# A change to a kernel

A Trainium2 kernel in Tile for eight cores. Each change is traced through the code before it is run; then its result is given, and at the end why.

## The inputs

From the reference program:

~~~python
kernel_name = 'mk_adaln_d1_jaxref_r4_f00bca'
~~~

The reference program's inputs, by name, type and shape, before any split over the cores:

~~~text
L0_attn_x: bfloat16 [4, 1024, 256]
L0_attn_rms_scale: bfloat16 [256]
L0_attn_split_scale: bfloat16 [256]
L0_attn_W_K: bfloat16 [256, 512]
L0_attn_W_ugg: bfloat16 [256, 1536]
L0_attn_W_out: bfloat16 [512, 256]
L0_ffn_Wg: bfloat16 [256, 8]
L0_ffn_bg: bfloat16 [8]
L0_ffn_W1: bfloat16 [8, 256, 1024]
L0_ffn_b1: bfloat16 [8, 1024]
L0_ffn_W2: bfloat16 [8, 1024, 256]
L0_ffn_b2: bfloat16 [8, 256]
L0_c: bfloat16 [4, 256]
L0_wmod: bfloat16 [256, 1536]
~~~

## The kernel

This version passes the check below.

~~~python
import concourse.bass as bass
import concourse.tile as tile
from concourse import mybir
from concourse.libnrt import (
    PhysicalAddress,
    get_dma_mask_from_physical,
    logical_to_physical_core_id,
)
from concourse.masks import make_identity
AF = mybir.ActivationFunctionType
ALU = mybir.AluOpType
BF = mybir.dt.bfloat16
F32 = mybir.dt.float32
U32 = mybir.dt.uint32
ET = mybir.EngineType
P = 128
T = 4
D = 256
NE = 8
GROUPS = [(0, 2), (2, 1), (3, 1)]
def input_shard_spec():
    return {
        "L0_attn_x": (("core_a", "core_b"), "hbm", None),
        "L0_c": (("core_a", "core_b"), None),
    }
def _route(arm, src_rank, dst_rank):
    base = arm.logical - arm.logical % 8
    s = logical_to_physical_core_id(base + src_rank, arm.node_id_4)
    d = logical_to_physical_core_id(base + dst_rank, arm.node_id_4)
    pa = PhysicalAddress.from_phys(d)
    return pa.pnc, pa.rid, get_dma_mask_from_physical(s, d)
def kernel(tc: tile.TileContext, ins: dict, outs: list) -> None:
    nc = tc.nc
    out = outs[0]
    chip = [list(range(8))]
    with (
        tc.tile_pool(name="sb", bufs=1) as sb,
        tc.tile_pool(name="wk", bufs=3) as wk,
        tc.tile_pool(name="ps", bufs=8, space=bass.MemoryType.PSUM) as psp,
    ):
        def bank(shape, dt=F32):
            return psp.tile(shape, dt, name="bank", tag="bank")
        cin = sb.tile([P, 4], F32, name="cin")
        allr = sb.tile([P, 8, T, D], BF, name="allr")
        nc.gpsimd.memset(cin[:], 0.0)
        cB = sb.tile([P, D], BF, name="cB")
        nc.scalar.dma_start(out=cB[:], in_=ins["L0_c"][0:1, :].to_broadcast([P, D]))
        x = sb.tile([P, T, D], BF, name="x")
        xv = ins["L0_attn_x"][0].rearrange("(t p) d -> p t d", p=P)
        nc.sync.dma_start(out=x[:, 0:2], in_=xv[:, 0:2])
        nc.sync.dma_start(out=x[:, 2:4], in_=xv[:, 2:4])
        wmod = sb.tile([P, 2, 6 * D], BF, name="wmod")
        wmv = ins["L0_wmod"][:, :].rearrange("(k p) n -> p k n", p=P)
        nc.scalar.dma_start(out=wmod[:, :, 0:512], in_=wmv[:, :, 0:512])
        stg = sb.tile([72, P], BF, name="stg")
        nc.gpsimd.memset(stg[:], 0.0)
        nc.gpsimd.dma_start(out=stg[0:64, :], in_=ins["L0_ffn_b1"][:, :].rearrange("e (j p) -> (e j) p", p=P))
        nc.gpsimd.dma_start(out=stg[64:66, :], in_=ins["L0_attn_rms_scale"][:].rearrange("(k p) -> k p", p=P))
        nc.gpsimd.dma_start(out=stg[66:68, :], in_=ins["L0_attn_split_scale"][:].rearrange("(k p) -> k p", p=P))
        watt = sb.tile([P, 2, 2048], BF, name="watt")
        nc.sync.dma_start(out=watt[:, :, 0:512], in_=ins["L0_attn_W_K"][:, :].rearrange("(k p) n -> p k n", p=P))
        nc.sync.dma_start(out=watt[:, :, 512:2048], in_=ins["L0_attn_W_ugg"][:, :].rearrange("(k p) n -> p k n", p=P))
        nc.sync.dma_start(out=wmod[:, :, 512:1536], in_=wmv[:, :, 512:1536])
        wout = sb.tile([P, 4, D], BF, name="wout")
        nc.sync.dma_start(out=wout[:], in_=ins["L0_attn_W_out"][:, :].rearrange("(k p) n -> p k n", p=P))
        wg = sb.tile([P, 2, NE], BF, name="wg")
        nc.gpsimd.dma_start(out=wg[:], in_=ins["L0_ffn_Wg"][:, :].rearrange("(k p) n -> p k n", p=P))
        bgB = sb.tile([P, NE], BF, name="bgB")
        nc.gpsimd.dma_start(out=bgB[:], in_=ins["L0_ffn_bg"][:].unsqueeze(0).to_broadcast([P, NE]))
        b2 = sb.tile([NE, D], BF, name="b2")
        nc.gpsimd.dma_start(out=b2[:], in_=ins["L0_ffn_b2"][:, :])
        w1 = [sb.tile([P, 2, 1024], BF, name=f"w1_{e}") for e in range(NE)]
        w2 = [sb.tile([P, 8, D], BF, name=f"w2_{e}") for e in range(NE)]
        for e in range(NE):
            nc.sync.dma_start(out=w1[e][:], in_=ins["L0_ffn_W1"][e].rearrange("(k p) f -> p k f", p=P))
            nc.sync.dma_start(out=w2[e][:], in_=ins["L0_ffn_W2"][e].rearrange("(k p) f -> p k f", p=P))
        ident = sb.tile([P, P], BF, name="ident")
        make_identity(nc, ident[:])
        mhalf = sb.tile([P, 4], F32, name="mhalf")
        nc.vector.memset(mhalf[:], -0.5)
        phalf = sb.tile([P, 4], F32, name="phalf")
        nc.vector.memset(phalf[:], 0.5)
        iota8 = sb.tile([P, NE], F32, name="iota8")
        for e in range(NE):
            nc.vector.memset(iota8[:, e : e + 1], float(e))
        Kt = [sb.tile([P, 513], F32, name=f"Kt{j}") for j in range(4)]
        for j in range(4):
            nc.gpsimd.memset(Kt[j][:, 0:1], 1.0)
        sg = sb.tile([P, D], BF, name="sg")
        nc.scalar.activation(sg[:], cB[:], AF.Sigmoid)
        sc = sb.tile([P, D], BF, name="sc")
        nc.vector.tensor_tensor(sc[:], cB[:], sg[:], op=ALU.mult)
        pt = bank([P, 2, P], BF)
        for k in range(2):
            nc.tensor.transpose(pt[:, k], sc[:, k * P : (k + 1) * P], ident[:])
        scT = sb.tile([P, 2, P], BF, name="scT")
        nc.vector.tensor_copy(scT[:], pt[:])
        def modrow(g):
            m = bank([P, 512])
            for k in range(2):
                nc.tensor.matmul(m[:], lhsT=scT[:, k], rhs=wmod[:, k, g * 512 : (g + 1) * 512], start=k == 0, stop=k == 1)
            return m
        saB = sb.tile([P, D], BF, name="saB")
        caB = sb.tile([P, D], BF, name="caB")
        m0 = modrow(0)
        nc.vector.tensor_copy(saB[:], m0[:, 0:D])
        nc.vector.tensor_scalar_add(caB[:], m0[:, D : 2 * D], 1.0)
        ptc = bank([P, 72], BF)
        nc.tensor.transpose(ptc[:], stg[:], ident[0:72, 0:72])
        cols = sb.tile([P, 72], F32, name="cols")
        nc.vector.tensor_copy(cols[:], ptc[:])
        ccol = sb.tile([P, 2], F32, name="ccol")
        nc.vector.tensor_tensor(ccol[:], cols[:, 64:66], cols[:, 66:68], op=ALU.mult)
        h = sb.tile([P, T, D], BF, name="h")
        xnT = sb.tile([P, 2, 512], BF, name="xnT")
        ptx = [bank([P, 512], BF) for _ in range(2)]
        def ln_stats(src_tiles, n):
            mv = wk.tile([P, n, 2], F32, name="mv")
            for i, s in enumerate(src_tiles):
                st = wk.tile([P, 6], F32, name="st")
                nc.vector.bn_stats(st[:], s)
                nc.vector.bn_aggr(mv[:, i], st[:])
            ve = wk.tile([P, n], F32, name="ve")
            nc.vector.tensor_scalar_add(ve[:], mv[:, :, 1], 1e-5)
            rs = wk.tile([P, n], F32, name="rs")
            nc.gpsimd.tensor_tensor(rs[:], ve[:], mhalf[:, 0:n], op=ALU.pow)
            return mv, rs
        for hp in range(2):
            ts = [2 * hp, 2 * hp + 1]
            mv, rs = ln_stats([x[:, t] for t in ts], 2)
            ss = wk.tile([P, 2], F32, name="ss")
            for i, t in enumerate(ts):
                xa = wk.tile([P, D], F32, name="xa")
                nc.vector.scalar_tensor_tensor(xa[:], x[:, t], mv[:, i, 0:1], caB[:], op0=ALU.subtract, op1=ALU.mult)
                nc.vector.scalar_tensor_tensor(h[:, t], xa[:], rs[:, i : i + 1], saB[:], op0=ALU.mult, op1=ALU.add)
                junk = wk.tile([P, D], BF, name="junk")
                nc.scalar.activation(junk[:], h[:, t], AF.Square, scale=1.0 / 16.0, accum_out=ss[:, i : i + 1])
            nrm = wk.tile([P, 2], F32, name="nrm")
            nc.gpsimd.tensor_tensor(nrm[:], ss[:], phalf[:, 0:2], op=ALU.pow)
            ne = wk.tile([P, 2], F32, name="ne")
            nc.vector.tensor_scalar_add(ne[:], nrm[:], 1e-8)
            rn = wk.tile([P, 2], F32, name="rn")
            nc.vector.reciprocal(rn[:], ne[:])
            for i, t in enumerate(ts):
                xn = wk.tile([P, D], BF, name="xn")
                nc.vector.tensor_scalar_mul(xn[:], h[:, t], rn[:, i : i + 1])
                for k in range(2):
                    nc.tensor.transpose(ptx[k][:, t * P : (t + 1) * P], xn[:, k * P : (k + 1) * P], ident[:])
        nc.vector.tensor_scalar_mul(xnT[:, 0], ptx[0][:], ccol[:, 0:1])
        nc.scalar.activation(xnT[:, 1], ptx[1][:], AF.Copy, scale=ccol[:, 1:2])
        o = [sb.tile([P, 512], BF, name=f"o{j}") for j in range(4)]
        ogs = [sb.tile([P, 512], BF, name=f"og{j}") for j in range(4)]
        us = [sb.tile([P, 512], BF, name=f"u{j}") for j in range(4)]
        gos = [sb.tile([P, 512], BF, name=f"go{j}") for j in range(4)]
        carry = sb.tile([P, 4], F32, name="carry")
        def proj(col):
            m = bank([P, 512])
            for k in range(2):
                nc.tensor.matmul(m[:], lhsT=watt[:, k, col : col + P], rhs=xnT[:, k], start=k == 0, stop=k == 1)
            return m
        for j in range(4):
            pk = proj(j * P)
            nc.scalar.activation(Kt[j][:, 1:513], pk[:], AF.Sigmoid)
            omk = wk.tile([P, 512], BF, name="omk")
            nc.scalar.activation(omk[:], pk[:], AF.Sigmoid, scale=-1.0)
            pg = proj(1024 + j * P)
            sgi = wk.tile([P, 512], BF, name="sgi")
            nc.scalar.activation(sgi[:], pg[:], AF.Sigmoid)
            pu = proj(512 + j * P)
            g2 = wk.tile([P, 512], BF, name="g2")
            nc.vector.tensor_tensor(g2[:], omk[:], sgi[:], op=ALU.mult)
            nc.vector.tensor_tensor(us[j][:], pu[:], g2[:], op=ALU.mult)
        for j in range(4):
            po = proj(1536 + j * P)
            nc.scalar.activation(gos[j][:], po[:], AF.Sigmoid)
        def clamp(dst, src):
            s1 = wk.tile([P, D], F32, name="s1")
            nc.vector.tensor_scalar(s1[:], src, 0.0, 0.5, op0=ALU.is_ge, op1=ALU.subtract)
            a1 = wk.tile([P, D], F32, name="a1")
            nc.scalar.activation(a1[:], src, AF.Abs, scale=2.0)
            nc.vector.scalar_tensor_tensor(dst, a1[:], 0.5, s1[:], op0=ALU.max, op1=ALU.mult)
        gaB = sb.tile([P, D], F32, name="gaB")
        gbB = sb.tile([P, D], F32, name="gbB")
        sbB = sb.tile([P, D], BF, name="sbB")
        cbB = sb.tile([P, D], BF, name="cbB")
        m1 = modrow(1)
        clamp(gaB[:], m1[:, 0:D])
        nc.vector.tensor_copy(sbB[:], m1[:, D : 2 * D])
        m2 = modrow(2)
        nc.vector.tensor_scalar_add(cbB[:], m2[:, 0:D], 1.0)
        clamp(gbB[:], m2[:, D : 2 * D])
        woutg = sb.tile([P, 4, D], BF, name="woutg")
        for j in range(4):
            nc.gpsimd.tensor_tensor(woutg[:, j], wout[:, j], gaB[:], op=ALU.mult)
        x2 = sb.tile([P, T, D], F32, name="x2")
        for t in range(T):
            nc.gpsimd.tensor_tensor(x2[:, t], h[:, t], gaB[:], op=ALU.mult)
            nc.gpsimd.tensor_tensor(x2[:, t], x2[:, t], x[:, t], op=ALU.add)
        with tc.collective(replica_groups=chip, shared_outs=[cin[:], allr[:]], sems=1 + len(GROUPS)) as cc:
            for arm in tc.SwitchCoreId([ET.Pool]):
                if arm.logical % 2 == 1:
                    _, _, m = _route(arm, arm.logical % 8 - 1, arm.logical % 8)
                    cc.wait_inc(cc.sems[0], bin(m).count("1"), acquire=[cin[:]])
            for j in range(4):
                nc.vector.tensor_tensor_scan(o[j][:], Kt[j][:, 0:512], us[j][:], cin[:, j : j + 1], op0=ALU.mult, op1=ALU.add)
                nc.vector.tensor_tensor(carry[:, j : j + 1], Kt[j][:, 512:513], o[j][:, 511:512], op=ALU.mult)
                nc.vector.tensor_tensor(ogs[j][:], o[j][:], gos[j][:], op=ALU.mult)
            for arm in tc.SwitchCoreId([ET.Pool]):
                r = arm.logical % 8
                if r % 2 == 0:
                    pid, rid, m = _route(arm, r, r + 1)
                    cc.remote_dma(cin[:], carry[:], remote_sem=cc.sems[0], pid=pid, routing_id=rid, dma_engine_mask=m)
            h2T = sb.tile([P, 2, 512], BF, name="h2T")
            acc = [sb.tile([P, D], F32, name=f"acc{t}") for t in range(T)]
            cw = [sb.tile([P, NE], F32, name=f"cw{t}") for t in range(T)]
            for t in range(T):
                py = bank([P, D])
                for j in range(4):
                    nc.tensor.matmul(py[:], lhsT=ogs[j][:, t * P : (t + 1) * P], rhs=woutg[:, j], start=j == 0, stop=j == 3)
                nc.vector.tensor_tensor(x2[:, t], x2[:, t], py[:], op=ALU.add)
                mv, rs = ln_stats([x2[:, t]], 1)
                xa = wk.tile([P, D], F32, name="xa")
                nc.vector.scalar_tensor_tensor(xa[:], x2[:, t], mv[:, 0, 0:1], cbB[:], op0=ALU.subtract, op1=ALU.mult)
                h2 = wk.tile([P, D], BF, name="h2")
                nc.vector.scalar_tensor_tensor(h2[:], xa[:], rs[:, 0:1], sbB[:], op0=ALU.mult, op1=ALU.add)
                pth = bank([P, 2, P], BF)
                for k in range(2):
                    nc.tensor.transpose(pth[:, k], h2[:, k * P : (k + 1) * P], ident[:])
                nc.scalar.activation(h2T[:, :, t * P : (t + 1) * P], pth[:], AF.Copy)
            for t in range(T):
                pl = bank([P, NE])
                for k in range(2):
                    nc.tensor.matmul(pl[:], lhsT=h2T[:, k, t * P : (t + 1) * P], rhs=wg[:, k], start=k == 0, stop=k == 1)
                lg = wk.tile([P, NE], F32, name="lg")
                nc.vector.tensor_tensor(lg[:], pl[:], bgB[:], op=ALU.add)
                v8 = wk.tile([P, 8], F32, name="v8")
                i8 = wk.tile([P, 8], U32, name="i8")
                nc.vector.max_with_indices(v8[:], i8[:], lg[:])
                f8 = wk.tile([P, 2], F32, name="f8")
                nc.vector.tensor_copy(f8[:], i8[:, 0:2])
                dl = wk.tile([P, 8], F32, name="dl")
                nc.vector.tensor_scalar(dl[:], v8[:], v8[:, 0:1], None, op0=ALU.subtract)
                sp = wk.tile([P, 8], F32, name="sp")
                sn = wk.tile([P, 8], F32, name="sn")
                nc.scalar.activation(sp[:], dl[:], AF.Sigmoid)
                nc.scalar.activation(sn[:], dl[:], AF.Sigmoid, scale=-1.0)
                rsn = wk.tile([P, 8], F32, name="rsn")
                nc.vector.reciprocal(rsn[:], sn[:])
                ex = wk.tile([P, 8], F32, name="ex")
                nc.vector.tensor_tensor(ex[:], sp[:], rsn[:], op=ALU.mult)
                z = wk.tile([P, 1], F32, name="z")
                nc.vector.reduce_sum(z[:], ex[:], axis=mybir.AxisListType.X)
                s2 = wk.tile([P, 1], F32, name="s2")
                nc.vector.tensor_tensor(s2[:], ex[:, 0:1], ex[:, 1:2], op=ALU.add)
                dn = wk.tile([P, 1], F32, name="dn")
                nc.vector.scalar_tensor_tensor(dn[:], z[:], 1e-8, s2[:], op0=ALU.mult, op1=ALU.add)
                rd = wk.tile([P, 1], F32, name="rd")
                nc.vector.reciprocal(rd[:], dn[:])
                w12 = wk.tile([P, 2], F32, name="w12")
                nc.vector.tensor_scalar_mul(w12[:], ex[:, 0:2], rd[:, 0:1])
                oh = wk.tile([P, NE], F32, name="oh")
                nc.vector.tensor_scalar(oh[:], iota8[:], f8[:, 0:1], w12[:, 0:1], op0=ALU.is_equal, op1=ALU.mult)
                oh2 = wk.tile([P, NE], F32, name="oh2")
                nc.vector.tensor_scalar(oh2[:], iota8[:], f8[:, 1:2], w12[:, 1:2], op0=ALU.is_equal, op1=ALU.mult)
                nc.vector.tensor_tensor(cw[t][:], oh[:], oh2[:], op=ALU.add)
                cwb = wk.tile([P, NE], BF, name="cwb")
                nc.vector.tensor_copy(cwb[:], cw[t][:])
                pcw = bank([NE, P], BF)
                nc.tensor.transpose(pcw[:], cwb[:], ident[:])
                cwT = wk.tile([NE, P], BF, name="cwT")
                nc.vector.tensor_copy(cwT[:], pcw[:])
                pb = bank([P, D])
                nc.tensor.matmul(pb[:], lhsT=cwT[:], rhs=b2[:], start=True, stop=True)
                nc.vector.tensor_copy(acc[t][:], pb[:])
            res = [sb.tile([P, n, D], BF, name=f"res{g}") for g, (_, n) in enumerate(GROUPS)]
            units = [(g, e) for g in range(len(GROUPS)) for e in range(NE)]
            hTs = {}
            def ffn1(g, e):
                t0, n = GROUPS[g]
                G = n * P
                hT = wk.tile([P, 8, 256], BF, name="hT")
                per = 512 // G
                for f0 in range(0, 8, per):
                    pf = bank([P, per, G])
                    for i in range(per):
                        f = f0 + i
                        for k in range(2):
                            nc.tensor.matmul(pf[:, i], lhsT=w1[e][:, k, f * P : (f + 1) * P], rhs=h2T[:, k, t0 * P : t0 * P + G], start=k == 0, stop=k == 1)
                    for i in range(per):
                        f = f0 + i
                        nc.scalar.activation(hT[:, f, 0:G], pf[:, i], AF.Gelu_apprx_tanh, bias=cols[:, e * 8 + f : e * 8 + f + 1])
                hTs[g, e] = hT
            def ffn2(g, e):
                t0, n = GROUPS[g]
                hT = hTs.pop((g, e))
                for i in range(n):
                    t = t0 + i
                    py = bank([P, D])
                    for f in range(8):
                        nc.tensor.matmul(py[:], lhsT=hT[:, f, i * P : (i + 1) * P], rhs=w2[e][:, f], start=f == 0, stop=f == 7)
                    nc.vector.scalar_tensor_tensor(acc[t][:], py[:], cw[t][:, e : e + 1], acc[t][:], op0=ALU.mult, op1=ALU.add)
            def finish(g):
                t0, n = GROUPS[g]
                for i in range(n):
                    t = t0 + i
                    fo = wk.tile([P, D], F32, name="fo")
                    nc.vector.tensor_tensor(fo[:], acc[t][:], gbB[:], op=ALU.mult)
                    nc.vector.tensor_tensor(res[g][:, i], fo[:], x2[:, t], op=ALU.add)
                for arm in tc.SwitchCoreId([ET.Pool]):
                    r = arm.logical % 8
                    if r == 0:
                        tot = sum(bin(_route(arm, q, 0)[2]).count("1") for q in range(1, 8))
                        cc.wait_inc(cc.sems[1 + g], tot, acquire=[allr[:, :, t0 : t0 + n]])
                    else:
                        pid, rid, m = _route(arm, r, 0)
                        cc.remote_dma(allr[:, r, t0 : t0 + n], res[g][:], remote_sem=cc.sems[1 + g], pid=pid, routing_id=rid, dma_engine_mask=m)
                for arm in tc.SwitchCoreId([ET.SP]):
                    if arm.logical % 8 == 0:
                        ov = out[:, :, :].rearrange("b (h t p) d -> p (b h) t d", h=2, p=P)
                        nc.sync.dma_start(out=ov[:, 0, t0 : t0 + n], in_=res[g][:])
                        for t in range(t0, t0 + n):
                            nc.sync.dma_start(out=ov[:, 1:8, t], in_=allr[:, 1:8, t])
            prev = None
            for u in units:
                ffn1(*u)
                if prev is not None:
                    ffn2(*prev)
                    if prev[1] == NE - 1:
                        finish(prev[0])
                prev = u
            ffn2(*prev)
            finish(prev[0])
~~~

## The check

Each version is built for the chip and then run in the instruction-level simulator with its race detector on. The run must end, and the outputs must be finite and agree with the reference within bounds. A version can fail by a data race, a semaphore race, a deadlock, NaN or inf, wrong values, a read of memory that it has not written, or a refusal by the build. The simulator fills memory that was never written with NaN and refuses most reads of bytes that still belong to an earlier tile. Tile gives a tile its slot at its first write; tiles of one tag take their slots in the order in which the code first writes them, while other ready work may be reordered; a deadlock over slots is found when the kernel is built.

## Change 1, to the kernel above

~~~diff
--- before.py
+++ after.py
@@ -17,7 +17,7 @@
 T = 4
 D = 256
 NE = 8
-GROUPS = [(0, 2), (2, 1), (3, 1)]
+GROUPS = [(0, 2), (2, 2)]
 def input_shard_spec():
     return {
         "L0_attn_x": (("core_a", "core_b"), "hbm", None),
@@ -40,238 +40,314 @@
     ):
         def bank(shape, dt=F32):
             return psp.tile(shape, dt, name="bank", tag="bank")
-        cin = sb.tile([P, 4], F32, name="cin")
+        cins = [sb.tile([P, 1], F32, name=f"cin{j}") for j in range(4)]
         allr = sb.tile([P, 8, T, D], BF, name="allr")
-        nc.gpsimd.memset(cin[:], 0.0)
-        cB = sb.tile([P, D], BF, name="cB")
-        nc.scalar.dma_start(out=cB[:], in_=ins["L0_c"][0:1, :].to_broadcast([P, D]))
+        for j in range(4):
+            nc.vector.memset(cins[j][:], 0.0)
+        cT = sb.tile([P, 2], BF, name="cT")
+        nc.scalar.dma_start(out=cT[:], in_=ins["L0_c"][0, :].rearrange("(k p) -> p k", p=P))
         x = sb.tile([P, T, D], BF, name="x")
         xv = ins["L0_attn_x"][0].rearrange("(t p) d -> p t d", p=P)
-        nc.sync.dma_start(out=x[:, 0:2], in_=xv[:, 0:2])
-        nc.sync.dma_start(out=x[:, 2:4], in_=xv[:, 2:4])
         wmod = sb.tile([P, 2, 6 * D], BF, name="wmod")
         wmv = ins["L0_wmod"][:, :].rearrange("(k p) n -> p k n", p=P)
+        nc.sync.dma_start(out=x[:, 0:2], in_=xv[:, 0:2])
         nc.scalar.dma_start(out=wmod[:, :, 0:512], in_=wmv[:, :, 0:512])
-        stg = sb.tile([72, P], BF, name="stg")
-        nc.gpsimd.memset(stg[:], 0.0)
-        nc.gpsimd.dma_start(out=stg[0:64, :], in_=ins["L0_ffn_b1"][:, :].rearrange("e (j p) -> (e j) p", p=P))
+        nc.sync.dma_start(out=x[:, 2:4], in_=xv[:, 2:4])
+        ident = sb.tile([P, P], BF, name="ident")
+        make_identity(nc, ident[:])
+        stg = sb.tile([68, P], BF, name="stg")
         nc.gpsimd.dma_start(out=stg[64:66, :], in_=ins["L0_attn_rms_scale"][:].rearrange("(k p) -> k p", p=P))
         nc.gpsimd.dma_start(out=stg[66:68, :], in_=ins["L0_attn_split_scale"][:].rearrange("(k p) -> k p", p=P))
-        watt = sb.tile([P, 2, 2048], BF, name="watt")
-        nc.sync.dma_start(out=watt[:, :, 0:512], in_=ins["L0_attn_W_K"][:, :].rearrange("(k p) n -> p k n", p=P))
-        nc.sync.dma_start(out=watt[:, :, 512:2048], in_=ins["L0_attn_W_ugg"][:, :].rearrange("(k p) n -> p k n", p=P))
-        nc.sync.dma_start(out=wmod[:, :, 512:1536], in_=wmv[:, :, 512:1536])
+        nc.scalar.dma_start(out=stg[0:64, :], in_=ins["L0_ffn_b1"][:, :].rearrange("e (j p) -> (e j) p", p=P))
+        wk_ = [sb.tile([P, 2, 512], BF, name=f"watt{i}") for i in range(4)]
+        uggv = ins["L0_attn_W_ugg"][:, :].rearrange("(k p) n -> p k n", p=P)
+        nc.sync.dma_start(out=wk_[0][:], in_=ins["L0_attn_W_K"][:, :].rearrange("(k p) n -> p k n", p=P))
+        nc.sync.dma_start(out=wk_[2][:], in_=uggv[:, :, 512:1024])
+        nc.sync.dma_start(out=wk_[1][:], in_=uggv[:, :, 0:512])
+        wmod2 = sb.tile([P, 2, 1024], BF, name="wmod2")
+        nc.sync.dma_start(out=wmod2[:], in_=wmv[:, :, 512:1536])
+        nc.sync.dma_start(out=wk_[3][:], in_=uggv[:, :, 1024:1536])
         wout = sb.tile([P, 4, D], BF, name="wout")
         nc.sync.dma_start(out=wout[:], in_=ins["L0_attn_W_out"][:, :].rearrange("(k p) n -> p k n", p=P))
         wg = sb.tile([P, 2, NE], BF, name="wg")
-        nc.gpsimd.dma_start(out=wg[:], in_=ins["L0_ffn_Wg"][:, :].rearrange("(k p) n -> p k n", p=P))
+        nc.sync.dma_start(out=wg[:], in_=ins["L0_ffn_Wg"][:, :].rearrange("(k p) n -> p k n", p=P))
         bgB = sb.tile([P, NE], BF, name="bgB")
-        nc.gpsimd.dma_start(out=bgB[:], in_=ins["L0_ffn_bg"][:].unsqueeze(0).to_broadcast([P, NE]))
+        nc.sync.dma_start(out=bgB[:], in_=ins["L0_ffn_bg"][:].unsqueeze(0).to_broadcast([P, NE]))
         b2 = sb.tile([NE, D], BF, name="b2")
-        nc.gpsimd.dma_start(out=b2[:], in_=ins["L0_ffn_b2"][:, :])
+        nc.sync.dma_start(out=b2[:], in_=ins["L0_ffn_b2"][:, :])
         w1 = [sb.tile([P, 2, 1024], BF, name=f"w1_{e}") for e in range(NE)]
         w2 = [sb.tile([P, 8, D], BF, name=f"w2_{e}") for e in range(NE)]
         for e in range(NE):
             nc.sync.dma_start(out=w1[e][:], in_=ins["L0_ffn_W1"][e].rearrange("(k p) f -> p k f", p=P))
             nc.sync.dma_start(out=w2[e][:], in_=ins["L0_ffn_W2"][e].rearrange("(k p) f -> p k f", p=P))
-        ident = sb.tile([P, P], BF, name="ident")
-        make_identity(nc, ident[:])
+        order = tc.manual_schedule(engines={ET.PE, ET.Activation, ET.DVE, ET.Pool})
+        order.__enter__()
         mhalf = sb.tile([P, 4], F32, name="mhalf")
         nc.vector.memset(mhalf[:], -0.5)
         phalf = sb.tile([P, 4], F32, name="phalf")
         nc.vector.memset(phalf[:], 0.5)
-        iota8 = sb.tile([P, NE], F32, name="iota8")
+        iota8 = sb.tile([P, T, NE], F32, name="iota8")
         for e in range(NE):
-            nc.vector.memset(iota8[:, e : e + 1], float(e))
+            nc.vector.memset(iota8[:, :, e : e + 1], float(e))
         Kt = [sb.tile([P, 513], F32, name=f"Kt{j}") for j in range(4)]
         for j in range(4):
-            nc.gpsimd.memset(Kt[j][:, 0:1], 1.0)
-        sg = sb.tile([P, D], BF, name="sg")
-        nc.scalar.activation(sg[:], cB[:], AF.Sigmoid)
-        sc = sb.tile([P, D], BF, name="sc")
-        nc.vector.tensor_tensor(sc[:], cB[:], sg[:], op=ALU.mult)
-        pt = bank([P, 2, P], BF)
+            nc.vector.memset(Kt[j][:, 0:1], 1.0)
+        wz = sb.tile([P, 512], BF, name="wz")
+        nc.vector.memset(wz[:], 0.0)
+        def warm(n):
+            pw = bank([P, 512])
+            for _ in range(n):
+                nc.tensor.matmul(pw[:], lhsT=wz[:, 0:P], rhs=wz[:], start=True, stop=True)
+        warm(8)
+        sg = sb.tile([P, 2], F32, name="sg")
+        nc.scalar.activation(sg[:], cT[:], AF.Sigmoid)
+        sc = sb.tile([P, 2], F32, name="sc")
+        hi = sb.tile([P, 2, P], BF, name="hi")
+        lo = sb.tile([P, 2, P], BF, name="lo")
+        slo = sb.tile([P, 2], F32, name="slo")
+        mvs = [wk.tile([P, 2, 2], F32, name=f"mv{hp}") for hp in range(2)]
+        rss = [wk.tile([P, 2], F32, name=f"rs{hp}") for hp in range(2)]
+        def stats(hp, srcs):
+            for i, s in enumerate(srcs):
+                st = wk.tile([P, 6], F32, name="st")
+                nc.vector.bn_stats(st[:], s)
+                nc.vector.bn_aggr(mvs[hp][:, i], st[:])
+            ve = wk.tile([P, 2], F32, name="ve")
+            nc.vector.tensor_scalar_add(ve[:], mvs[hp][:, :, 1], 1e-5)
+            nc.gpsimd.tensor_tensor(rss[hp][:], ve[:], mhalf[:, 0:2], op=ALU.pow)
+        stats(0, [x[:, 0], x[:, 1]])
+        nc.vector.tensor_tensor(sc[:], cT[:], sg[:], op=ALU.mult)
+        nc.vector.tensor_copy(hi[:], sc[:].unsqueeze(2).to_broadcast([P, 2, P]))
+        m0 = bank([P, 512])
         for k in range(2):
-            nc.tensor.transpose(pt[:, k], sc[:, k * P : (k + 1) * P], ident[:])
-        scT = sb.tile([P, 2, P], BF, name="scT")
-        nc.vector.tensor_copy(scT[:], pt[:])
-        def modrow(g):
-            m = bank([P, 512])
-            for k in range(2):
-                nc.tensor.matmul(m[:], lhsT=scT[:, k], rhs=wmod[:, k, g * 512 : (g + 1) * 512], start=k == 0, stop=k == 1)
-            return m
+            nc.tensor.matmul(m0[:], lhsT=hi[:, k], rhs=wmod[:, k, 0:512], start=k == 0, stop=k == 1)
         saB = sb.tile([P, D], BF, name="saB")
         caB = sb.tile([P, D], BF, name="caB")
-        m0 = modrow(0)
-        nc.vector.tensor_copy(saB[:], m0[:, 0:D])
-        nc.vector.tensor_scalar_add(caB[:], m0[:, D : 2 * D], 1.0)
-        ptc = bank([P, 72], BF)
-        nc.tensor.transpose(ptc[:], stg[:], ident[0:72, 0:72])
-        cols = sb.tile([P, 72], F32, name="cols")
+        nc.scalar.activation(saB[:], m0[:, 0:D], AF.Copy)
+        nc.scalar.activation(caB[:], m0[:, D : 2 * D], AF.Copy, bias=1.0)
+        stats(1, [x[:, 2], x[:, 3]])
+        zz = sb.tile([P, T, D], BF, name="zz")
+        h = sb.tile([P, T, D], BF, name="h")
+        xnT = sb.tile([P, 2, 512], BF, name="xnT")
+        ptx = [bank([P, 512], BF) for _ in range(2)]
+        sss = [wk.tile([P, 2], F32, name=f"ss{hp}") for hp in range(2)]
+        rns = [wk.tile([P, 2], F32, name=f"rn{hp}") for hp in range(2)]
+        def zrow(hp):
+            for i in range(2):
+                nc.vector.tensor_scalar(zz[:, 2 * hp + i], x[:, 2 * hp + i], mvs[hp][:, i, 0:1], rss[hp][:, i : i + 1], op0=ALU.subtract, op1=ALU.mult)
+        def hrow(hp):
+            s = slice(2 * hp, 2 * hp + 2)
+            nc.vector.tensor_tensor(h[:, s], zz[:, s], caB[:].unsqueeze(1).to_broadcast([P, 2, D]), op=ALU.mult)
+            nc.vector.tensor_tensor(h[:, s], h[:, s], saB[:].unsqueeze(1).to_broadcast([P, 2, D]), op=ALU.add)
+            for i in range(2):
+                junk = wk.tile([P, D], BF, name="junk")
+                nc.scalar.activation(junk[:], h[:, 2 * hp + i], AF.Square, scale=1.0 / 16.0, accum_out=sss[hp][:, i : i + 1])
+            nrm = wk.tile([P, 2], F32, name="nrm")
+            nc.gpsimd.tensor_tensor(nrm[:], sss[hp][:], phalf[:, 0:2], op=ALU.pow)
+            return nrm
+        def xnrow(hp, nrm):
+            ne = wk.tile([P, 2], F32, name="ne")
+            nc.vector.tensor_scalar_add(ne[:], nrm[:], 1e-8)
+            nc.vector.reciprocal(rns[hp][:], ne[:])
+            for i in range(2):
+                t = 2 * hp + i
+                xn = wk.tile([P, D], BF, name="xn")
+                nc.vector.tensor_scalar_mul(xn[:], h[:, t], rns[hp][:, i : i + 1])
+                for k in range(2):
+                    nc.tensor.transpose(ptx[k][:, t * P : (t + 1) * P], xn[:, k * P : (k + 1) * P], ident[:])
+        zrow(0)
+        nr0 = hrow(0)
+        ptc = bank([P, 68], BF)
+        nc.tensor.transpose(ptc[:], stg[:], ident[0:68, 0:68])
+        zrow(1)
+        nr1 = hrow(1)
+        cols = sb.tile([P, 68], F32, name="cols")
         nc.vector.tensor_copy(cols[:], ptc[:])
         ccol = sb.tile([P, 2], F32, name="ccol")
         nc.vector.tensor_tensor(ccol[:], cols[:, 64:66], cols[:, 66:68], op=ALU.mult)
-        h = sb.tile([P, T, D], BF, name="h")
-        xnT = sb.tile([P, 2, 512], BF, name="xnT")
-        ptx = [bank([P, 512], BF) for _ in range(2)]
-        def ln_stats(src_tiles, n):
-            mv = wk.tile([P, n, 2], F32, name="mv")
-            for i, s in enumerate(src_tiles):
-                st = wk.tile([P, 6], F32, name="st")
-                nc.vector.bn_stats(st[:], s)
-                nc.vector.bn_aggr(mv[:, i], st[:])
-            ve = wk.tile([P, n], F32, name="ve")
-            nc.vector.tensor_scalar_add(ve[:], mv[:, :, 1], 1e-5)
-            rs = wk.tile([P, n], F32, name="rs")
-            nc.gpsimd.tensor_tensor(rs[:], ve[:], mhalf[:, 0:n], op=ALU.pow)
-            return mv, rs
-        for hp in range(2):
-            ts = [2 * hp, 2 * hp + 1]
-            mv, rs = ln_stats([x[:, t] for t in ts], 2)
-            ss = wk.tile([P, 2], F32, name="ss")
-            for i, t in enumerate(ts):
-                xa = wk.tile([P, D], F32, name="xa")
-                nc.vector.scalar_tensor_tensor(xa[:], x[:, t], mv[:, i, 0:1], caB[:], op0=ALU.subtract, op1=ALU.mult)
-                nc.vector.scalar_tensor_tensor(h[:, t], xa[:], rs[:, i : i + 1], saB[:], op0=ALU.mult, op1=ALU.add)
-                junk = wk.tile([P, D], BF, name="junk")
-                nc.scalar.activation(junk[:], h[:, t], AF.Square, scale=1.0 / 16.0, accum_out=ss[:, i : i + 1])
-            nrm = wk.tile([P, 2], F32, name="nrm")
-            nc.gpsimd.tensor_tensor(nrm[:], ss[:], phalf[:, 0:2], op=ALU.pow)
-            ne = wk.tile([P, 2], F32, name="ne")
-            nc.vector.tensor_scalar_add(ne[:], nrm[:], 1e-8)
-            rn = wk.tile([P, 2], F32, name="rn")
-            nc.vector.reciprocal(rn[:], ne[:])
-            for i, t in enumerate(ts):
-                xn = wk.tile([P, D], BF, name="xn")
-                nc.vector.tensor_scalar_mul(xn[:], h[:, t], rn[:, i : i + 1])
-                for k in range(2):
-                    nc.tensor.transpose(ptx[k][:, t * P : (t + 1) * P], xn[:, k * P : (k + 1) * P], ident[:])
+        xnrow(0, nr0)
+        xnrow(1, nr1)
         nc.vector.tensor_scalar_mul(xnT[:, 0], ptx[0][:], ccol[:, 0:1])
         nc.scalar.activation(xnT[:, 1], ptx[1][:], AF.Copy, scale=ccol[:, 1:2])
         o = [sb.tile([P, 512], BF, name=f"o{j}") for j in range(4)]
         ogs = [sb.tile([P, 512], BF, name=f"og{j}") for j in range(4)]
         us = [sb.tile([P, 512], BF, name=f"u{j}") for j in range(4)]
         gos = [sb.tile([P, 512], BF, name=f"go{j}") for j in range(4)]
-        carry = sb.tile([P, 4], F32, name="carry")
-        def proj(col):
+        carry = [sb.tile([P, 1], F32, name=f"carry{j}") for j in range(4)]
+        def proj(i, j):
             m = bank([P, 512])
             for k in range(2):
-                nc.tensor.matmul(m[:], lhsT=watt[:, k, col : col + P], rhs=xnT[:, k], start=k == 0, stop=k == 1)
+                nc.tensor.matmul(m[:], lhsT=wk_[i][:, k, j * P : (j + 1) * P], rhs=xnT[:, k], start=k == 0, stop=k == 1)
             return m
-        for j in range(4):
-            pk = proj(j * P)
+        def gates(j):
+            pk = proj(0, j)
             nc.scalar.activation(Kt[j][:, 1:513], pk[:], AF.Sigmoid)
             omk = wk.tile([P, 512], BF, name="omk")
             nc.scalar.activation(omk[:], pk[:], AF.Sigmoid, scale=-1.0)
-            pg = proj(1024 + j * P)
+            pg = proj(2, j)
             sgi = wk.tile([P, 512], BF, name="sgi")
             nc.scalar.activation(sgi[:], pg[:], AF.Sigmoid)
-            pu = proj(512 + j * P)
+            pu = proj(1, j)
+            return omk, sgi, pu
+        def uprod(j, omk, sgi, pu):
             g2 = wk.tile([P, 512], BF, name="g2")
             nc.vector.tensor_tensor(g2[:], omk[:], sgi[:], op=ALU.mult)
             nc.vector.tensor_tensor(us[j][:], pu[:], g2[:], op=ALU.mult)
-        for j in range(4):
-            po = proj(1536 + j * P)
-            nc.scalar.activation(gos[j][:], po[:], AF.Sigmoid)
+        gaB = sb.tile([P, D], BF, name="gaB")
+        gbB = sb.tile([P, D], F32, name="gbB")
+        mcol = sb.tile([P, 4], F32, name="mcol")
+        def modrow2(col):
+            m = bank([P, D])
+            for k in range(2):
+                nc.tensor.matmul(m[:], lhsT=hi[:, k], rhs=wmod2[:, k, col : col + D], start=k == 0, stop=False)
+            for k in range(2):
+                nc.tensor.matmul(m[:], lhsT=lo[:, k], rhs=wmod2[:, k, col : col + D], start=False, stop=k == 1)
+            return m
         def clamp(dst, src):
             s1 = wk.tile([P, D], F32, name="s1")
             nc.vector.tensor_scalar(s1[:], src, 0.0, 0.5, op0=ALU.is_ge, op1=ALU.subtract)
             a1 = wk.tile([P, D], F32, name="a1")
             nc.scalar.activation(a1[:], src, AF.Abs, scale=2.0)
             nc.vector.scalar_tensor_tensor(dst, a1[:], 0.5, s1[:], op0=ALU.max, op1=ALU.mult)
-        gaB = sb.tile([P, D], F32, name="gaB")
-        gbB = sb.tile([P, D], F32, name="gbB")
-        sbB = sb.tile([P, D], BF, name="sbB")
-        cbB = sb.tile([P, D], BF, name="cbB")
-        m1 = modrow(1)
-        clamp(gaB[:], m1[:, 0:D])
-        nc.vector.tensor_copy(sbB[:], m1[:, D : 2 * D])
-        m2 = modrow(2)
-        nc.vector.tensor_scalar_add(cbB[:], m2[:, 0:D], 1.0)
-        clamp(gbB[:], m2[:, D : 2 * D])
+        g_0 = gates(0)
+        nc.vector.tensor_tensor(slo[:], sc[:], hi[:, :, 0], op=ALU.subtract)
+        nc.vector.tensor_copy(lo[:], slo[:].unsqueeze(2).to_broadcast([P, 2, P]))
+        mga = modrow2(0)
+        clamp(gaB[:], mga[:])
+        uprod(0, *g_0)
+        hg = sb.tile([P, T, D], BF, name="hg")
         woutg = sb.tile([P, 4, D], BF, name="woutg")
-        for j in range(4):
-            nc.gpsimd.tensor_tensor(woutg[:, j], wout[:, j], gaB[:], op=ALU.mult)
-        x2 = sb.tile([P, T, D], F32, name="x2")
-        for t in range(T):
-            nc.gpsimd.tensor_tensor(x2[:, t], h[:, t], gaB[:], op=ALU.mult)
-            nc.gpsimd.tensor_tensor(x2[:, t], x2[:, t], x[:, t], op=ALU.add)
-        with tc.collective(replica_groups=chip, shared_outs=[cin[:], allr[:]], sems=1 + len(GROUPS)) as cc:
+        gaBB = gaB[:].unsqueeze(1).to_broadcast([P, 2, D])
+        for q in range(2):
+            s = slice(2 * q, 2 * q + 2)
+            nc.gpsimd.tensor_tensor(woutg[:, s], wout[:, s], gaBB, op=ALU.mult)
+        for q in range(2):
+            s = slice(2 * q, 2 * q + 2)
+            nc.gpsimd.tensor_tensor(hg[:, s], h[:, s], gaBB, op=ALU.mult)
+        g_1 = gates(1)
+        uprod(1, *g_1)
+        g_2 = gates(2)
+        with tc.collective(replica_groups=chip, shared_outs=[c[:] for c in cins] + [allr[:]], sems=4 + len(GROUPS)) as cc:
             for arm in tc.SwitchCoreId([ET.Pool]):
                 if arm.logical % 2 == 1:
                     _, _, m = _route(arm, arm.logical % 8 - 1, arm.logical % 8)
-                    cc.wait_inc(cc.sems[0], bin(m).count("1"), acquire=[cin[:]])
+                    for j in range(4):
+                        cc.wait_inc(cc.sems[j], bin(m).count("1"), acquire=[cins[j][:]])
+            def scan(j):
+                nc.vector.tensor_tensor_scan(o[j][:], Kt[j][:, 0:512], us[j][:], cins[j][:], op0=ALU.mult, op1=ALU.add)
+                nc.vector.tensor_tensor(carry[j][:], Kt[j][:, 512:513], o[j][:, 511:512], op=ALU.mult)
+            def og(j):
+                nc.vector.tensor_tensor(ogs[j][:], o[j][:], gos[j][:], op=ALU.mult)
+            scan(0)
+            uprod(2, *g_2)
+            scan(1)
+            g_3 = gates(3)
+            uprod(3, *g_3)
+            scan(2)
             for j in range(4):
-                nc.vector.tensor_tensor_scan(o[j][:], Kt[j][:, 0:512], us[j][:], cin[:, j : j + 1], op0=ALU.mult, op1=ALU.add)
-                nc.vector.tensor_tensor(carry[:, j : j + 1], Kt[j][:, 512:513], o[j][:, 511:512], op=ALU.mult)
-                nc.vector.tensor_tensor(ogs[j][:], o[j][:], gos[j][:], op=ALU.mult)
+                po = proj(3, j)
+                nc.scalar.activation(gos[j][:], po[:], AF.Sigmoid)
+            junk = wk.tile([P, 1], F32, name="junk1")
+            nc.scalar.activation(junk[:], mhalf[:, 0:1], AF.Gelu_apprx_tanh)
+            og(0)
+            scan(3)
+            og(1)
+            og(2)
+            og(3)
             for arm in tc.SwitchCoreId([ET.Pool]):
                 r = arm.logical % 8
                 if r % 2 == 0:
                     pid, rid, m = _route(arm, r, r + 1)
-                    cc.remote_dma(cin[:], carry[:], remote_sem=cc.sems[0], pid=pid, routing_id=rid, dma_engine_mask=m)
+                    for j in range(4):
+                        cc.remote_dma(cins[j][:], carry[j][:], remote_sem=cc.sems[j], pid=pid, routing_id=rid, dma_engine_mask=m)
+            pmc = bank([P, 4])
+            for i in range(4):
+                for k in range(2):
+                    nc.tensor.matmul(pmc[:, i : i + 1], lhsT=wmod2[:, k, 256 + i * P : 256 + (i + 1) * P], rhs=hi[:, k, 0:1], start=k == 0, stop=k == 1)
+            nc.scalar.activation(mcol[:, 0:2], pmc[:, 0:2], AF.Copy)
+            nc.scalar.activation(mcol[:, 2:4], pmc[:, 2:4], AF.Copy, bias=1.0)
             h2T = sb.tile([P, 2, 512], BF, name="h2T")
+            x2 = sb.tile([P, T, D], F32, name="x2")
+            z2 = sb.tile([P, T, D], BF, name="z2")
+            px = [bank([P, 2, D]) for _ in range(2)]
+            for hp in range(2):
+                ts = slice(2 * hp, 2 * hp + 2)
+                nc.tensor.matmul(px[hp][:], lhsT=ident[:], rhs=x[:, ts], start=True, stop=False)
+                nc.tensor.matmul(px[hp][:], lhsT=ident[:], rhs=hg[:, ts], start=False, stop=False)
+            for j in range(4):
+                for t in range(T):
+                    nc.tensor.matmul(px[t // 2][:, t % 2], lhsT=ogs[j][:, t * P : (t + 1) * P], rhs=woutg[:, j], start=False, stop=j == 3 and t % 2 == 1)
+            for hp in range(2):
+                stats(hp, [px[hp][:, 0], px[hp][:, 1]])
+            for hp in range(2):
+                nmr = wk.tile([P, 1], F32, name="nmr")
+                nc.vector.scalar_tensor_tensor(nmr[:], mvs[hp][:, 1, 0:1], -1.0, rss[hp][:, 1:2], op0=ALU.mult, op1=ALU.mult)
+                nc.scalar.activation(z2[:, 2 * hp + 1], px[hp][:, 1], AF.Identity, bias=nmr[:], scale=rss[hp][:, 1:2])
+                nc.vector.tensor_scalar(z2[:, 2 * hp], px[hp][:, 0], mvs[hp][:, 0, 0:1], rss[hp][:, 0:1], op0=ALU.subtract, op1=ALU.mult)
+                pth = [bank([P, 256], BF) for _ in range(2)]
+                for i in range(2):
+                    for k in range(2):
+                        nc.tensor.transpose(pth[k][:, i * P : (i + 1) * P], z2[:, 2 * hp + i, k * P : (k + 1) * P], ident[:])
+                s = slice(hp * 256, hp * 256 + 256)
+                nc.scalar.activation(h2T[:, 0, s], pth[0][:], AF.Identity, bias=mcol[:, 0:1], scale=mcol[:, 2:3])
+                nc.vector.tensor_scalar(h2T[:, 1, s], pth[1][:], mcol[:, 3:4], mcol[:, 1:2], op0=ALU.mult, op1=ALU.add)
+            for hp in range(2):
+                nc.scalar.activation(x2[:, 2 * hp : 2 * hp + 2], px[hp][:], AF.Copy)
+            mgb = modrow2(768)
+            clamp(gbB[:], mgb[:])
             acc = [sb.tile([P, D], F32, name=f"acc{t}") for t in range(T)]
-            cw = [sb.tile([P, NE], F32, name=f"cw{t}") for t in range(T)]
+            cw = sb.tile([P, T, NE], F32, name="cw")
+            pl = bank([P, T, NE])
             for t in range(T):
-                py = bank([P, D])
-                for j in range(4):
-                    nc.tensor.matmul(py[:], lhsT=ogs[j][:, t * P : (t + 1) * P], rhs=woutg[:, j], start=j == 0, stop=j == 3)
-                nc.vector.tensor_tensor(x2[:, t], x2[:, t], py[:], op=ALU.add)
-                mv, rs = ln_stats([x2[:, t]], 1)
-                xa = wk.tile([P, D], F32, name="xa")
-                nc.vector.scalar_tensor_tensor(xa[:], x2[:, t], mv[:, 0, 0:1], cbB[:], op0=ALU.subtract, op1=ALU.mult)
-                h2 = wk.tile([P, D], BF, name="h2")
-                nc.vector.scalar_tensor_tensor(h2[:], xa[:], rs[:, 0:1], sbB[:], op0=ALU.mult, op1=ALU.add)
-                pth = bank([P, 2, P], BF)
                 for k in range(2):
-                    nc.tensor.transpose(pth[:, k], h2[:, k * P : (k + 1) * P], ident[:])
-                nc.scalar.activation(h2T[:, :, t * P : (t + 1) * P], pth[:], AF.Copy)
+                    nc.tensor.matmul(pl[:, t], lhsT=h2T[:, k, t * P : (t + 1) * P], rhs=wg[:, k], start=k == 0, stop=k == 1)
+            lg = sb.tile([P, T, NE], F32, name="lg")
+            nc.vector.tensor_tensor(lg[:], pl[:], bgB[:].unsqueeze(1).to_broadcast([P, T, NE]), op=ALU.add)
+            v8 = sb.tile([P, T, 8], F32, name="v8")
+            i8 = sb.tile([P, T, 8], U32, name="i8")
             for t in range(T):
-                pl = bank([P, NE])
-                for k in range(2):
-                    nc.tensor.matmul(pl[:], lhsT=h2T[:, k, t * P : (t + 1) * P], rhs=wg[:, k], start=k == 0, stop=k == 1)
-                lg = wk.tile([P, NE], F32, name="lg")
-                nc.vector.tensor_tensor(lg[:], pl[:], bgB[:], op=ALU.add)
-                v8 = wk.tile([P, 8], F32, name="v8")
-                i8 = wk.tile([P, 8], U32, name="i8")
-                nc.vector.max_with_indices(v8[:], i8[:], lg[:])
-                f8 = wk.tile([P, 2], F32, name="f8")
-                nc.vector.tensor_copy(f8[:], i8[:, 0:2])
-                dl = wk.tile([P, 8], F32, name="dl")
-                nc.vector.tensor_scalar(dl[:], v8[:], v8[:, 0:1], None, op0=ALU.subtract)
-                sp = wk.tile([P, 8], F32, name="sp")
-                sn = wk.tile([P, 8], F32, name="sn")
-                nc.scalar.activation(sp[:], dl[:], AF.Sigmoid)
-                nc.scalar.activation(sn[:], dl[:], AF.Sigmoid, scale=-1.0)
-                rsn = wk.tile([P, 8], F32, name="rsn")
-                nc.vector.reciprocal(rsn[:], sn[:])
-                ex = wk.tile([P, 8], F32, name="ex")
-                nc.vector.tensor_tensor(ex[:], sp[:], rsn[:], op=ALU.mult)
-                z = wk.tile([P, 1], F32, name="z")
-                nc.vector.reduce_sum(z[:], ex[:], axis=mybir.AxisListType.X)
-                s2 = wk.tile([P, 1], F32, name="s2")
-                nc.vector.tensor_tensor(s2[:], ex[:, 0:1], ex[:, 1:2], op=ALU.add)
-                dn = wk.tile([P, 1], F32, name="dn")
-                nc.vector.scalar_tensor_tensor(dn[:], z[:], 1e-8, s2[:], op0=ALU.mult, op1=ALU.add)
-                rd = wk.tile([P, 1], F32, name="rd")
-                nc.vector.reciprocal(rd[:], dn[:])
-                w12 = wk.tile([P, 2], F32, name="w12")
-                nc.vector.tensor_scalar_mul(w12[:], ex[:, 0:2], rd[:, 0:1])
-                oh = wk.tile([P, NE], F32, name="oh")
-                nc.vector.tensor_scalar(oh[:], iota8[:], f8[:, 0:1], w12[:, 0:1], op0=ALU.is_equal, op1=ALU.mult)
-                oh2 = wk.tile([P, NE], F32, name="oh2")
-                nc.vector.tensor_scalar(oh2[:], iota8[:], f8[:, 1:2], w12[:, 1:2], op0=ALU.is_equal, op1=ALU.mult)
-                nc.vector.tensor_tensor(cw[t][:], oh[:], oh2[:], op=ALU.add)
-                cwb = wk.tile([P, NE], BF, name="cwb")
-                nc.vector.tensor_copy(cwb[:], cw[t][:])
-                pcw = bank([NE, P], BF)
-                nc.tensor.transpose(pcw[:], cwb[:], ident[:])
-                cwT = wk.tile([NE, P], BF, name="cwT")
+                nc.vector.max_with_indices(v8[:, t], i8[:, t], lg[:, t])
+            f8 = sb.tile([P, T, 2], F32, name="f8")
+            nc.vector.tensor_copy(f8[:], i8[:, :, 0:2])
+            dl = sb.tile([P, T, 8], F32, name="dl")
+            nc.vector.tensor_tensor(dl[:], v8[:], v8[:, :, 0:1].to_broadcast([P, T, 8]), op=ALU.subtract)
+            th = sb.tile([P, T, 8], F32, name="th")
+            nc.scalar.activation(th[:], dl[:], AF.Tanh, scale=0.5)
+            oh = sb.tile([P, T, NE], F32, name="oh")
+            nc.vector.tensor_tensor(oh[:], iota8[:], f8[:, :, 0:1].to_broadcast([P, T, NE]), op=ALU.is_equal)
+            oh2 = sb.tile([P, T, NE], F32, name="oh2")
+            nc.vector.tensor_tensor(oh2[:], iota8[:], f8[:, :, 1:2].to_broadcast([P, T, NE]), op=ALU.is_equal)
+            omt = sb.tile([P, T, 8], F32, name="omt")
+            nc.vector.tensor_scalar(omt[:], th[:], -1.0, 1.0, op0=ALU.mult, op1=ALU.add)
+            rom = sb.tile([P, T, 8], F32, name="rom")
+            nc.vector.reciprocal(rom[:], omt[:])
+            ex = sb.tile([P, T, 8], F32, name="ex")
+            nc.vector.scalar_tensor_tensor(ex[:], th[:], 1.0, rom[:], op0=ALU.add, op1=ALU.mult)
+            z = sb.tile([P, T, 1], F32, name="z")
+            nc.vector.reduce_sum(z[:], ex[:], axis=mybir.AxisListType.X)
+            s2 = sb.tile([P, T, 1], F32, name="s2")
+            nc.vector.tensor_tensor(s2[:], ex[:, :, 0:1], ex[:, :, 1:2], op=ALU.add)
+            dn = sb.tile([P, T, 1], F32, name="dn")
+            nc.vector.scalar_tensor_tensor(dn[:], z[:], 1e-8, s2[:], op0=ALU.mult, op1=ALU.add)
+            rd = sb.tile([P, T, 1], F32, name="rd")
+            nc.vector.reciprocal(rd[:], dn[:])
+            w12 = sb.tile([P, T, 2], F32, name="w12")
+            nc.vector.tensor_tensor(w12[:], ex[:, :, 0:2], rd[:].to_broadcast([P, T, 2]), op=ALU.mult)
+            nc.vector.tensor_tensor(oh[:], oh[:], w12[:, :, 0:1].to_broadcast([P, T, NE]), op=ALU.mult)
+            nc.vector.tensor_tensor(oh2[:], oh2[:], w12[:, :, 1:2].to_broadcast([P, T, NE]), op=ALU.mult)
+            nc.vector.tensor_tensor(cw[:], oh[:], oh2[:], op=ALU.add)
+            cwb = sb.tile([P, T, NE], BF, name="cwb")
+            nc.vector.tensor_copy(cwb[:], cw[:])
+            def acc_init():
+                pcw = bank([NE, T, P], BF)
+                for t in range(T):
+                    nc.tensor.transpose(pcw[:, t], cwb[:, t], ident[:])
+                cwT = sb.tile([NE, T, P], BF, name="cwT")
                 nc.vector.tensor_copy(cwT[:], pcw[:])
-                pb = bank([P, D])
-                nc.tensor.matmul(pb[:], lhsT=cwT[:], rhs=b2[:], start=True, stop=True)
-                nc.vector.tensor_copy(acc[t][:], pb[:])
+                for t in range(T):
+                    pb = bank([P, D])
+                    nc.tensor.matmul(pb[:], lhsT=cwT[:, t], rhs=b2[:], start=True, stop=True)
+                    nc.vector.tensor_copy(acc[t][:], pb[:])
             res = [sb.tile([P, n, D], BF, name=f"res{g}") for g, (_, n) in enumerate(GROUPS)]
             units = [(g, e) for g in range(len(GROUPS)) for e in range(NE)]
             hTs = {}
@@ -298,7 +374,7 @@
                     py = bank([P, D])
                     for f in range(8):
                         nc.tensor.matmul(py[:], lhsT=hT[:, f, i * P : (i + 1) * P], rhs=w2[e][:, f], start=f == 0, stop=f == 7)
-                    nc.vector.scalar_tensor_tensor(acc[t][:], py[:], cw[t][:, e : e + 1], acc[t][:], op0=ALU.mult, op1=ALU.add)
+                    nc.vector.scalar_tensor_tensor(acc[t][:], py[:], cw[:, t, e : e + 1], acc[t][:], op0=ALU.mult, op1=ALU.add)
             def finish(g):
                 t0, n = GROUPS[g]
                 for i in range(n):
@@ -310,10 +386,10 @@
                     r = arm.logical % 8
                     if r == 0:
                         tot = sum(bin(_route(arm, q, 0)[2]).count("1") for q in range(1, 8))
-                        cc.wait_inc(cc.sems[1 + g], tot, acquire=[allr[:, :, t0 : t0 + n]])
+                        cc.wait_inc(cc.sems[4 + g], tot, acquire=[allr[:, :, t0 : t0 + n]])
                     else:
                         pid, rid, m = _route(arm, r, 0)
-                        cc.remote_dma(allr[:, r, t0 : t0 + n], res[g][:], remote_sem=cc.sems[1 + g], pid=pid, routing_id=rid, dma_engine_mask=m)
+                        cc.remote_dma(allr[:, r, t0 : t0 + n], res[g][:], remote_sem=cc.sems[4 + g], pid=pid, routing_id=rid, dma_engine_mask=m)
                 for arm in tc.SwitchCoreId([ET.SP]):
                     if arm.logical % 8 == 0:
                         ov = out[:, :, :].rearrange("b (h t p) d -> p (b h) t d", h=2, p=P)
@@ -323,6 +399,8 @@
             prev = None
             for u in units:
                 ffn1(*u)
+                if u == (0, 1):
+                    acc_init()
                 if prev is not None:
                     ffn2(*prev)
                     if prev[1] == NE - 1:
@@ -330,3 +408,4 @@
                 prev = u
             ffn2(*prev)
             finish(prev[0])
+            order.__exit__(None, None, None)
~~~

### Trace

1. The diff, in order.
- `GROUPS` becomes `[(0, 2), (2, 2)]`.
- `cin` becomes four `[P, 1]` tiles `cins`, memset on VectorE. `cB` becomes the column layout `cT`.
- `stg` shrinks to 68 rows and loses its memset. `watt` is split into `wk_[0..3]`, and `wmod2` holds wmod columns 512 to 1535.
- `manual_schedule` covers PE, Activation, DVE and Pool. It is entered before the collective and left at the last line.
- New: the `warm` matmuls, `hi`/`lo`, `zz`, `hg`, `px`, `mcol`, batched routing and a late `acc_init`.
- Semaphores: 0 to 3 carry, 4 to 5 gather.

2. Is all of `stg` written before its transpose? The three DMAs write 0:64, 64:66 and 66:68, and the transpose reads 68 rows with `ident[0:68, 0:68]` into `[P, 68]`. Nothing is left over; `cols[:, 64:68]` is the last range used.

3. Does `cT` give the right rows? `cT[p, k] = c[k*128+p]`; `hi[:, k]` repeats that column 128 times. The matmul then yields the same sum over p and k in every output row, which is what the transposed broadcast gave. The source steps 128 elements in its last dim; the Trainium skill's DMA page says such a dim lowers to one descriptor per element: 256 here, slow but legal by that page.

4. Column offsets. `wmod` is written and read only in 0:512. `wmod2` 0:256 is the old 512:768 (ga). Columns 256 + i*128 for i = 0, 1 are the old 768:1024 (sb), and i = 2, 3 the old 1024:1280 (cb, with `bias=1.0`). `modrow2(768)` is the old 1280:1536 (gb). `uggv` 0:512, 512:1024 and 1024:1536 go to `wk_[1]`, `wk_[2]`, `wk_[3]`, matching u, g and og at the old 512, 1024 and 1536. These agree.

5. Is `lo` ready for `modrow2(0)`? `slo` subtracts `hi[:, :, 0]` from `sc`, and `lo` is copied from it before `mga`. The group is four matmuls, start on the first only and stop on the last. `hi` plus `lo` is closer to the fp32 silu than one bf16 value, which matters for the sign test in `clamp`.

6. PSUM groups. `px[hp]` is `[P, 2, 256]` fp32, 2048 bytes, exactly one bank. The identity matmul over 512 columns has start=True and sets every bit; `hg` adds; then j = 0..3 adds into each half with start=False. No other start enters that bank until release. For px[0] the last writes are j=3, t=0 with stop=False and t=1 with stop=True. Does half 0 lack a close? The skill's PSUM page says `last_mm` has no observable effect on hardware, so on a chip the sum is there.

7. `pmc`: four column groups in one bank, each with a start. Group i has both its k matmuls done before i+1 clears the bits; the data stays. `pl` is the same with t = 0..3. Neither loses a partial sum.

8. Bank conflicts: ACT reads `px[hp][:, 1]` while DVE reads `px[hp][:, 0]`. Do these meet in one bank? The PSUM page counts read against read as a collision. Both are accesses to one tile, and Tile serialises same-bank pairs of two engines within a tensor. The same covers `clamp`.

9. Can the fixed order starve the eight slots? Up to uprod(0) the live tiles are pk, pg, pu and mga, 4 at most. At scan(0) only `g_2`'s `pu` is held. In the middle, px0, px1 and two `pth` make 4, with the next pair's writes waiting only on earlier readers. At acc_init: pcw and pb beside the pf tiles, whose readers are already listed on ACT. Every release hangs on instructions earlier in program order, so no cycle forms.

10. `wk` with bufs=3: `omk`/`sgi` of pass 0 are held across `clamp` only, then one pass at a time. nr0 and nr1 need two `nrm` slots. `mvs`, `rss`, `sss` and `rns` have a tag each; the second `stats` rewrites `mvs` and `rss` after `zrow` has read them, an ordinary tracked WAR. `hT` holds two of three.

11. Does Pool order deadlock across cores? On odd cores Pool runs woutg and hg, then waits on sems 0..3. Even cores have no such wait: their scans read zeroed `cins`, and Pool sends four DMAs after scan(3). Odd scans then proceed, and the pow of the later `stats` follows. PE needs woutg and hg, both before the waits. Core 0 waits at `4 + g` in finish; cores 1 to 7 send on the same index. No ring.

12. Semaphores: sem j is met by one remote DMA from one even core, with count `bin(m).count("1")` and its own buffer `cins[j]` acquired. Total 4 + 2 = 6, indices 0..5. The remote write against the local memset: every `cins` tile is in `shared_outs`, as `cin` was, and the memset precedes the collective.

13. Routing: (1+tanh(d/2))/(1-tanh(d/2)) equals exp(d). With d ≤ 0 the denominator lies in [1, 2], so no division by zero. `ex[:, :, 0]` is 1, hence `dn` ≥ 1. `oh` compares `iota8` `[P, T, 8]` with the index, then multiplies by `w12`.

14. `acc_init` runs after ffn1(0,1) and before ffn2(0,0), so `acc[t]` is written before its first accumulate. GROUPS of 2: G=256, per=2, pf is 2048 bytes; `hT` width 256 fits. `allr[:, r, 2:4]` matches `res[1]` `[P, 2, D]`.

15. Engine rules: GpSimd touches only SBUF; each DVE op has one PSUM tensor input; the scalar pairs are fp32. `zz`, `z2`, `hg` and `gaB` in bf16 add roundings of about 2^-9, while x enters px exactly. This could only flip close routing ties.

16. `order.__exit__` runs inside the collective block; nothing printed says this is refused. The riskiest access is `px`, shared by PE, DVE and ACT, closed by the single start per bank and Tile's same-bank ordering. Remaining doubts are bf16 rounding and the builder's view of the strided load and scheduling scope. No step found a fault; the forecast is a pass.

Verdict before the run: it passes the check (chance of passing: 77 in 100).

### Result

The version passed the check.

## Why change 1 passed

A near version failed with a semaphore race:

~~~text
concourse.bass_interp.WorkerRaceCondition: Worker process crashed during simulation: 1 (exit code 1)
Worker 1 raised bass_rust.SemaphoreRace: core 6 (I-3096) increments semaphore 102:collective_1_88 from 16 to 24 and is ordered neither after DVE's earlier waits for it nor after every update those waits counted: on hardware it may be what one of them saw instead.
~~~

From that version to this one:

~~~diff
--- before.py
+++ after.py
@@ -387,8 +387,8 @@
                     if r == 0:
                         tot = sum(bin(_route(arm, q, 0)[2]).count("1") for q in range(1, 8))
-                        cc.wait_inc(cc.sems[1 + g], tot, acquire=[allr[:, :, t0 : t0 + n]])
+                        cc.wait_inc(cc.sems[4 + g], tot, acquire=[allr[:, :, t0 : t0 + n]])
                     else:
                         pid, rid, m = _route(arm, r, 0)
-                        cc.remote_dma(allr[:, r, t0 : t0 + n], res[g][:], remote_sem=cc.sems[1 + g], pid=pid, routing_id=rid, dma_engine_mask=m)
+                        cc.remote_dma(allr[:, r, t0 : t0 + n], res[g][:], remote_sem=cc.sems[4 + g], pid=pid, routing_id=rid, dma_engine_mask=m)
                 for arm in tc.SwitchCoreId([ET.SP]):
                     if arm.logical % 8 == 0:
~~~

The change moves the carry from one slot, `cc.sems[0]`, to four, `cc.sems[j]`, so the gather must move too. In the earlier kernel `cc.sems[1 + g]` was apart from the carry; with four carry slots, 1 and 2 are taken. The line that keeps it right is `cc.wait_inc(cc.sems[4 + g], ...)`, with the same index in the send.

Why core 0 is exposed, though no carry is sent to it: `wait_inc` here executes nothing itself and declares a count. The odd arms announce it, the scans stand after the join, and the join pads the even cores up to that count. So core 0's DVE also waits on slots 0 to 3 before `scan(j)`. That is a settled fact of the tools, not printed in the kernel.

In the near version core 6's gather raises slot 1 or 2 on core 0, and nothing orders that after core 0's scan waits or after every update those waits counted. The message says this: core 6's increment "from 16 to 24" is ordered neither after "DVE's earlier waits" nor after "every update those waits counted". That the receiver is core 0 is likely, since core 6 sends only to cores 7 and 0. The rule, from the message, for waits like these: another core's increment that earlier waits on its semaphore did not count must be ordered after those waits, or after every update those waits counted.

On a chip. No chip run of this version is shown, and a pass in the simulator leaves that open.

The trace in hindsight. Step 12 decided it: "indices 0..5" keeps carry and gather apart, though it omits the padding that makes core 0's DVE wait on slots 0 to 3.

Step 11 is false: "on odd cores Pool runs woutg and hg, then waits on sems 0..3" and "Even cores have no such wait". `wait_inc` here holds no engine; the scans on DVE wait, on even cores too, for the padded count.

Step 10 is false in "held across `clamp` only, then": pass 0 also spans the `slo` and `lo` copies, and pass 2 is held across `scan(0)`. One pass at a time is right, so three slots serve.

Step 16 left the builder's view of `order.__exit__` and the strided load open, and step 15 the bf16 rounding; the pass settles these for the check. Step 15's "each DVE op has one PSUM tensor input" should read at most one: the first product in `uprod`, for example, has none.

To carry over. When one collective semaphore is split into several, recount every other index into `cc.sems`. Include cores that receive nothing: a count announced in some arms becomes a padded wait on all of them after the join.
